# A change to a kernel

A Trainium2 kernel in raw Bass. Each change is traced through the code before it is run; then its result is given, and at the end why.

## The inputs

From the reference program:

~~~python
kernel_name = 'mk_decoder_postln_d2_seqx_r4_9d2732'
~~~

The reference program's inputs, by name, type and shape:

~~~text
x: float32 [4, 512, 256]
ctx_512: float32 [4, 1601, 128]
L0_attn_in_proj_weight: float32 [768, 256]
L0_attn_in_proj_bias: float32 [768]
L0_attn_out_proj_weight: float32 [256, 256]
L0_attn_out_proj_bias: float32 [256]
L0_xattn_Wq: float32 [256, 256]
L0_xattn_bq: float32 [256]
L0_xattn_Wk: float32 [128, 256]
L0_xattn_bk: float32 [256]
L0_xattn_Wv: float32 [128, 256]
L0_xattn_bv: float32 [256]
L0_ffn_w_router: float32 [16, 256]
L0_ffn_gate_up_proj: float32 [16, 256, 1024]
L0_ffn_down_proj: float32 [16, 512, 256]
L0_ffn_w_gate: float32 [512, 256]
L0_ffn_w_up: float32 [512, 256]
L0_ffn_w_down: float32 [256, 512]
L1_attn_wq_w: float32 [256, 256]
L1_attn_wq_b: float32 [256]
L1_attn_wk_w: float32 [256, 256]
L1_attn_wk_b: float32 [256]
L1_attn_wv_w: float32 [256, 256]
L1_attn_wv_b: float32 [256]
L1_attn_wo_w: float32 [256, 256]
L1_attn_wo_b: float32 [256]
L1_xattn_Wq: float32 [256, 256]
L1_xattn_bq: float32 [256]
L1_xattn_Wk: float32 [128, 256]
L1_xattn_bk: float32 [256]
L1_xattn_Wv: float32 [128, 256]
L1_xattn_bv: float32 [256]
L1_xattn_Wo: float32 [256, 256]
L1_xattn_bo: float32 [256]
L1_ffn_Wq: float32 [256, 256]
L1_ffn_routers: float32 [255, 256]
L1_ffn_leaf_keys: float32 [256, 256]
L1_ffn_leaf_values: float32 [256, 256]
L1_ffn_Wout_w: float32 [256, 256]
L1_ffn_Wout_b: float32 [256]
~~~

## The kernel

This version passes the check below. Parts that the changes do not touch are left out, as marked.

~~~python
from contextlib import ExitStack
import numpy as np
import concourse.bass as bass
from concourse import mybir
F32 = mybir.dt.float32
BF16 = mybir.dt.bfloat16
I32 = mybir.dt.int32
ALU = mybir.AluOpType
ACT = mybir.ActivationFunctionType
AX = mybir.AxisListType.X
P = 128
B, L, D = 4, 512, 256
N = B * L
T = N // P
TB = L // P
KD = D // P
H, HD = 16, 16
CTX, CD = 1601, 128
CT = -(-CTX // P)
E, F = 16, 512
FC = F // P
BANK = 512
EPS = 1e-5
SCALE = HD ** -0.5
G = 4
# ... lines 26 to 40 left out
def ctx_rows(kt):
    return min(P, CTX - kt * P)
class Env:
    pass
class Tail:
    def __init__(self, env, c, name, banks, tiles, kc, behind=0, inputs=True, copied=False):
        self.env, self.tiles, self.kc, self.banks, self.behind = env, tiles, kc, banks, behind
        self.tc = tc = len(tiles(0))
        self.ring = ring = TB // tc
        self.shared = banks[0] == banks[2]
        sb, sem = env.alloc(c)
        self.cT = sb(name + "_cT", [P, ring, KD, tc * P], F32) if inputs else None
        self.r = sb(name + "_r", [P, ring, tc, D], F32)
        self.st = sb(name + "_st", [P, ring, tc, 6], F32)
        self.mv = sb(name + "_mv", [P, ring, tc, 2], F32)
        self.ve = sb(name + "_ve", [P, ring, tc], F32)
        self.rstd = sb(name + "_rstd", [P, ring, tc], F32)
        self.s_cT_ps = sem(name + "_cT_ps")
        self.s_cT = sem(name + "_cT")
        self.s_proj = sem(name + "_proj")
        self.s_pr = sem(name + "_pr") if copied else None
        self.s_xb = sem(name + "_xb")
        self.s_r = sem(name + "_r")
        self.s_st = sem(name + "_st")
        self.s_mv = sem(name + "_mv")
        self.s_ve = sem(name + "_ve")
        self.s_rstd = sem(name + "_rstd")
        self.s_xn = sem(name + "_xn")
        self.s_xT_ps = sem(name + "_xT_ps")
        self.s_xT = sem(name + "_xT")
    def ps(self, which, c):
        width = 2 * BANK // self.ring
        at = self.banks[which] * BANK + c % self.ring * width
        return self.env.PS[:, at:at + width]
# ... lines 75 to 82 left out
    def turn(self, pe, ps, i, src):
        for k in range(KD):
            at = (k * self.tc + i) * P
            last = pe.transpose(ps[:, at:at + P], src[:, k * P:(k + 1) * P], self.env.ident)
        return last
    def pe_in(self, pe, c, nat, ready):
# ... lines 89 to 91 left out
        for i in range(self.tc):
            ready(i)
            last = self.turn(pe, self.ps(0, c), i, nat(i))
        last.then_inc(self.s_cT_ps, 1)
    def act_in(self, act, c):
        act.wait_ge(self.s_cT_ps, c + 1)
        self.free(act, self.s_proj, c)
        act.activation(self.cT[:, c % self.ring, :, :].rearrange("p k n -> p (k n)"), self.ps(0, c),
                       ACT.Copy).then_inc(self.s_cT, 1)
    def pe_proj(self, pe, c, w, lhs=None):
# ... lines 102 to 105 left out
        for i in range(self.tc):
            for k in range(self.kc):
                last = pe.matmul(self.ps(1, c)[:, i * D:(i + 1) * D], lhs(i, k), w(k),
                                 start=(k == 0), stop=(k == self.kc - 1))
        last.then_inc(self.s_proj, 1)
    def act_proj(self, act, c):
        act.wait_ge(self.s_proj, c + 1)
        self.free(act, self.s_xn, c)
        act.activation(self.r[:, c % self.ring, :, :].rearrange("p t n -> p (t n)"), self.ps(1, c),
                       ACT.Copy).then_inc(self.s_pr, 1)
# ... lines 116 to 123 left out
    def dve_sum(self, dve, c, biased=True):
# ... lines 125 to 128 left out
        dve.tensor_tensor(self.r[:, c % self.ring, :, :], self.ps(1, c).rearrange("p (t n) -> p t n", t=self.tc),
# ... lines 130 to 145 left out
    def dve_apply(self, dve, c):
        u = c % self.ring
        dve.wait_ge(self.s_rstd, c + 1)
        for i, t in enumerate(self.tiles(c)):
            last = dve.tensor_scalar(self.env.x[:, t, :], self.r[:, u, i, :], self.mv[:, u, i, 0:1],
                                     self.rstd[:, u, i:i + 1], ALU.subtract, ALU.mult)
# ... lines 152 to 155 left out
    def pe_out(self, pe, c):
        pe.wait_ge(self.s_xn, c + 1)
        self.free(pe, self.s_xT, c)
        for i, t in enumerate(self.tiles(c)):
            last = self.turn(pe, self.ps(2, c), i, self.env.x[:, t, :])
        last.then_inc(self.s_xT_ps, 1)
    def act_out(self, act, c):
# ... lines 163 to 165 left out
        width = self.tc * P
        for k in range(KD):
            last = act.activation(xT[:, k], self.ps(2, c)[:, k * width:(k + 1) * width].rearrange("p (t n) -> p t n", n=P),
                                  ACT.Copy)
# ... lines 170 to 180 left out
class Split:
    def __init__(self, env, c, name, width, bias, dst, slots, ring, rope=None, width_of=None):
        self.env, self.width, self.bias, self.dst, self.rope, self.ring = env, width, bias, dst, rope, ring
        self.width_of = width_of or (lambda n: width)
        self.slots = slots
        self.per = lambda n: sum(len(slot_runs(run)) for run in slots(n))
        sb, sem = env.alloc(c)
        self.rest = sb(name + "_rest", [P, ring, width], F32)
        if rope:
            self.ta = sb(name + "_ta", [P, 2, width], F32)
            self.tb = sb(name + "_tb", [P, 2, width], F32)
            self.whole = sb(name + "_whole", [P, ring, width], F32)
        self.parts = sb(name + "_parts", [P, ring, 3, width], BF16)
        self.s_full = sem(name + "_full")
        if rope:
            self.s_rot = sem(name + "_rot")
            self.s_whole = sem(name + "_whole")
        self.s_hi = sem(name + "_hi")
        self.s_rest = sem(name + "_rest")
        self.s_mid = sem(name + "_mid")
        self.s_lo = sem(name + "_lo")
        self.s_out = [sem(f"{name}_out{u}") for u in range(ring)]
    def freed(self, pe, n):
        pe.wait_ge(self.s_rot if self.rope else self.s_rest, n + 1)
    def act_hi(self, act, n, ps):
        u = n % self.ring
        if n >= self.ring:
            act.wait_ge(self.s_out[u], 16 * self.per(n) * (n // self.ring))
        if self.rope:
            act.wait_ge(self.s_whole, n + 1)
            act.activation(self.parts[:, u, 0, 0:self.width_of(n)], self.whole[:, u, :], ACT.Copy).then_inc(self.s_hi, 1)
        else:
            act.wait_ge(self.s_full, n + 1)
            act.activation(self.parts[:, u, 0, 0:self.width_of(n)], ps, ACT.Identity, bias=self.bias(n)).then_inc(self.s_hi, 1)
    def act_mid(self, act, n):
        act.wait_ge(self.s_rest, n + 1)
        act.activation(self.parts[:, n % self.ring, 1, 0:self.width_of(n)], self.rest[:, n % self.ring, 0:self.width_of(n)], ACT.Copy).then_inc(self.s_mid, 1)
    def dve_rot(self, dve, n, full, ps_a, ps_b):
        u = n % 2
        ba, bb = self.bias(n)
        dve.wait_ge(self.s_full, full)
# ... lines 222 to 225 left out
    def dve_rest(self, dve, n, ps=None):
        u = n % self.ring
        dve.wait_ge(self.s_hi, n + 1)
        if n >= self.ring:
            dve.wait_ge(self.s_lo, n - self.ring + 1)
        if self.rope:
            dve.tensor_tensor(self.rest[:, u, 0:self.width_of(n)], self.whole[:, u, :], self.parts[:, u, 0, 0:self.width_of(n)],
                              ALU.subtract).then_inc(self.s_rest, 1)
        else:
            dve.scalar_tensor_tensor(self.rest[:, u, 0:self.width_of(n)], ps, self.bias(n), self.parts[:, u, 0, 0:self.width_of(n)],
                                     ALU.add, ALU.subtract).then_inc(self.s_rest, 1)
    def pool_whole(self, pool, n):
        u = n % self.ring
        pool.wait_ge(self.s_rot, n + 1)
        if n >= self.ring:
            pool.wait_ge(self.s_rest, n - self.ring + 1)
        pool.tensor_tensor(self.whole[:, u, :], self.ta[:, n % 2, :], self.tb[:, n % 2, :], ALU.add).then_inc(self.s_whole, 1)
    def pool_lo(self, pool, n):
        u = n % self.ring
        pool.wait_ge(self.s_mid, n + 1)
        pool.tensor_tensor(self.parts[:, u, 2, 0:self.width_of(n)], self.rest[:, u, 0:self.width_of(n)], self.parts[:, u, 1, 0:self.width_of(n)],
                           ALU.subtract).then_inc(self.s_lo, 1)
    def sp_out(self, sp, n):
        sp.wait_ge(self.s_lo, n + 1)
        for dst, parts in zip(self.dst(n), self.slots(n)):
            for s0, slots, j, same in slot_runs(parts):
                src = self.parts[:, n % self.ring, j:j + (1 if same else slots), 0:self.width_of(n)]
                if same:
                    src = src.to_broadcast([P, slots, self.width_of(n)])
                to = dst if len(parts) == 1 else dst[:, s0:s0 + slots, :]
                sp.dma_start(to, src).then_inc(self.s_out[n % self.ring], 16)
# ... lines 257 to 262 stand in the diff
        sb, sem = env.alloc(c)
        self.v = sb(name + "_v", [P, 2, 4, H * VW], F32)
        self.s_zero = sem(name + "_zero")
        self.s_ones = sem(name + "_ones")
        self.s_full = sem(name + "_vfull")
        self.s_v = sem(name + "_v")
        self.s_out = [sem(f"{name}_vout{u}") for u in range(2)]
        self.sent = [0, 0]
        self.sent_before = []
        for n, (b, kts, rows) in enumerate(items):
            self.sent_before.append(self.sent[n % 2])
            self.sent[n % 2] += 16 * len(kts)
# ... lines 275 to 279 left out
    def act_copy(self, act, n, ps):
        b, kts, rows = self.items[n]
        k = len(kts)
        if n == 0:
            act.wait_ge(self.s_ones, 1)
        act.wait_ge(self.s_full, n + 1)
        if n >= 2:
            act.wait_ge(self.s_out[n % 2], self.sent_before[n])
        out = self.v[0:rows, n % 2, 0:k, :].rearrange("p k (h w) -> p (k h) w", w=VW)[:, :, 0:HD]
        act.activation(out, ps[0:rows, 0:k * D].rearrange("p (h d) -> p h d", d=HD), ACT.Copy).then_inc(self.s_v, 1)
    def sp_out(self, sp, n):
        b, kts, rows = self.items[n]
        sp.wait_ge(self.s_v, n + 1)
        for i, kt in enumerate(kts):
            sp.dma_start(self.dst[b * G:(b + 1) * G, kt * P:kt * P + rows, :].rearrange("g p n -> p g n"),
                         self.v[0:rows, n % 2, i, :].rearrange("p (g n) -> p g n", g=G)).then_inc(self.s_out[n % 2], 16)
    def sp_end(self, sp):
        for u in range(2):
            sp.wait_ge(self.s_out[u], self.sent[u])
def l0_attn(nc, env):
    w, PS = env.w, env.PS
# ... lines 301 to 318 stand in the diff
        half = sb("half", [P, 2, D], F32)
        sc = sb("sc", [P, B, B, H], F32)
        mx = sb("mx", [P, B, H], F32)
# ... lines 322 to 354 left out
        with nc.Block() as block:
            @block.sync
            def _(sp):
# ... lines 358 to 363 left out
                for b in range(B):
                    sp.dma_start(env.ctxT[:, b * CTX:(b + 1) * CTX], env.d["ctxT"][:, b * CTX:(b + 1) * CTX]).then_inc(s_c[b], 16)
                    if b == 0:
                        sp.dma_start(env.x[:, :, :], env.d["x"].rearrange("(t p) n -> p t n", p=P)).then_inc(s_x, 16)
                sp.dma_start(env.cf[:, CF_FIRST:CF], env.d["cf"][:, CF_FIRST:CF]).then_inc(s_wc, 16)
# ... lines 369 to 375 stand in the diff
            @block.tensor
            def _(pe):
# ... lines 378 to 398 left out
                def pair(p):
                    b, m = divmod(p // 2, KD)
# ... lines 401 to 408 stand in the diff
                                         env.ctxT[:, b * CTX + q:b * CTX + e], start=True, stop=True)
                    last.then_inc(keys.s_full, 1)
                    vb, kts, rows = vitems[p]
                    pe.wait_ge(s_c[vb], 16)
                    if p >= 1:
                        pe.wait_ge(val.s_v, p)
                    for j, kt in enumerate(kts):
                        last = pe.matmul(V_PS[0:rows, j * D:(j + 1) * D],
                                         env.ctxT[:, vb * CTX + kt * P:vb * CTX + kt * P + rows], w["x_wv"],
                                         start=True, stop=True)
                    last.then_inc(val.s_full, 1)
# ... lines 420 to 426 left out
                def output(c, read):
                    pe.wait_ge(s_qkv, read)
# ... lines 429 to 435 stand in the diff
                                      start=(k == 0), stop=(k == KD - 1))
                    for k in range(KD):
# ... lines 438 to 447 left out
                for c in range(TB):
# ... lines 449 to 451 left out
                    pair(4 * c)
# ... lines 453 to 458 left out
                    pair(4 * c + 1)
                    if ahead:
                        project(c + 1, 2)
                    pair(4 * c + 2)
# ... lines 463 to 466 left out
                    pair(4 * c + 3)
# ... lines 468 to 472 left out
            def _(act):
# ... lines 474 to 478 left out
                act.activation(env.cb[:, :], env.cf[:, 0:P], ACT.Copy)
                def read(c, s):
# ... lines 481 to 483 left out
                    act.activation(qkv[:, c % 2, s, :].rearrange("p (e n) -> p e n", e=2),
                                   PS[:, 0:2 * BANK].rearrange("p (e n) -> p e n", e=2)[:, :, 0:W3 // 2],
                                   ACT.Copy).then_inc(s_qkv, 1)
# ... lines 487 to 495 stand in the diff
                    ahead = c + 1 < TB
                    if ahead:
                        read(c + 1, 0)
                    pair(4 * c)
# ... lines 500 to 509 left out
                    pair(4 * c + 1)
                    if ahead:
                        read(c + 1, 2)
                    pair(4 * c + 2)
# ... lines 514 to 517 left out
                    pair(4 * c + 3)
# ... lines 519 to 521 left out
                act.activation(env.wf[:, :], W_PS[:, 0:KD * CD + 1], ACT.Copy)
                tail.act_out(act, TB - 1)
            @block.gpsimd
            def _(pool):
# ... lines 526 to 529 left out
                for i in range(0, ETILES, ZR):
                    n = min(ZR, ETILES - i)
                    pool.dma_start(env.xg[i * P:(i + n) * P, :].rearrange("(a p) n -> p a n", p=P),
# ... lines 533 to 547 stand in the diff
                steps = [0]
                def link(ins):
# ... lines 550 to 557 stand in the diff
                    for s in range(B):
                        pr = prod[:, s % 2, :, :].rearrange("p t (h d) -> p t h d", d=HD)
                        link(dve.tensor_tensor(pr, v5[:, s, :, 0:HD].unsqueeze(1).to_broadcast([P, B, H, HD]),
# ... lines 561 to 568 stand in the diff
                                      mx[:, :, :].unsqueeze(2).to_broadcast([P, B, B, H]),
                                      ALU.subtract).then_inc(s_sh, 1)
                    if c >= 1:
# ... lines 572 to 574 left out
                    link(dve.tensor_reduce(sm[:, :, :], ex[:, :, :, :].rearrange("p s t h -> p s h t"), AX, ALU.add))
                    link(dve.reciprocal(rs[:, :, :], sm[:, :, :]))
                    link(dve.tensor_tensor(ex[:, :, :, :], ex[:, :, :, :],
# ... lines 578 to 584 stand in the diff
                                              v5[:, :, :, 2 * HD:3 * HD], ALU.mult)
                        if s == B - 1:
                            m.then_inc(s_used, 1)
                            dve.wait_ge(s_used, c + 1)
                        else:
# ... lines 590 to 599 stand in the diff
                dve.memset(ones3[:, :], 1.0)
                link(dve.tensor_copy(bpart[:, 0, :], b3))
                link(dve.tensor_tensor(brow[:, 0, :], b3, bpart[:, 0, :], ALU.subtract))
                link(dve.tensor_copy(bpart[:, 1, :], brow[:, 0, :]))
                link(dve.tensor_tensor(brow[:, 1, :], brow[:, 0, :], bpart[:, 1, :], ALU.subtract))
# ... lines 605 to 616 left out
def l0_xattn(nc, env):
# ... lines 618 to 620 left out
    M_PS = PS[:, 6 * BANK:7 * BANK]
    O_PS = PS[:, 7 * BANK:8 * BANK]
    env.logits = M_PS[:, P:P + T * E]
# ... lines 624 to 629 stand in the diff
        qk = sb("qk", [P, N], F32)
        pr = sb("pr", [P, 2, CTX], F32)
        pT = sb("pT", [P, 2, CT, P], F32)
# ... lines 633 to 666 left out
        env.s_fw = sem("f_w")
        ROUNDS = ((0, 8), (8, CT))
        SPLIT = BANK // P
        bank = lambda n: PS[:, n * BANK:(n + 1) * BANK]
        with nc.Block() as block:
# ... lines 672 to 683 stand in the diff
                    for m in range(KD):
                        last = pe.matmul(bank(4 + b), wf[:, m * CD:(m + 1) * CD], env.xT[:, m, b * L:(b + 1) * L],
                                         start=(m == 0), stop=(m == KD - 1))
                    last.then_inc(s_fps, 1)
                def scores(t):
# ... lines 689 to 693 left out
                    for q in range(0, CTX, BANK):
                        e = min(q + BANK, CTX)
                        last = pe.matmul(S_PS[:, q:e], qk[:, t * P:(t + 1) * P],
                                         env.ctxT[:, b * CTX + q:b * CTX + e], start=True, stop=True)
                    last.then_inc(s_sps, 1)
                def turn(t, n):
                    k0, k1 = ROUNDS[n]
# ... lines 701 to 708 left out
                    for kt in range(k0, k1):
                        rows = ctx_rows(kt)
                        last = pe.transpose(P_PS[0:rows, (kt - k0) * P:(kt - k0 + 1) * P],
                                            pr[:, t % 2, kt * P:kt * P + rows], env.ident)
                    last.then_inc(s_pps, 1)
                def values(t):
# ... lines 715 to 723 left out
                    for n, (k0, k1) in enumerate(ROUNDS):
                        pe.wait_ge(s_pTa, 2 * t + n + 1)
                        for kt in range(k0, k1):
# ... lines 727 to 765 left out
            def _(act):
                def folded(b):
                    act.wait_ge(s_fps, b + 1)
                    act.activation(qk[:, b * L:(b + 1) * L], bank(4 + b), ACT.Identity,
                                   bias=wf[:, KD * CD:KD * CD + 1]).then_inc(s_f, 1)
                folded(0)
                folded(1)
                def turned(t, n):
# ... lines 774 to 776 left out
                    k0, k1 = ROUNDS[n]
                    last = act.activation(pT[:, t % 2, k0:k0 + SPLIT, :].rearrange("p k n -> p (k n)"),
                                          P_PS[:, 0:BANK], ACT.Copy)
                    if n == 1:
                        rows = ctx_rows(CT - 1)
                        last = act.activation(pT[0:rows, t % 2, CT - 1, :], P_PS[0:rows, BANK:BANK + P], ACT.Copy)
                    last.then_inc(s_pTa, 1)
                for t in range(T + 3):
                    if 1 <= t <= T:
                        turned(t - 1, 0)
                    if t >= 3:
# ... lines 788 to 793 stand in the diff
                        act.wait_ge(s_nb, t + 1)
                        act.activation(pr[:, t % 2, :], S_PS[:, 0:CTX], ACT.Exp, bias=nb[:, t:t + 1],
                                       accum_out=rsum[:, t:t + 1]).then_inc(s_pr, 1)
# ... lines 797 to 799 left out
                    if 1 <= t <= T:
                        act.wait_ge(s_zps, t)
                        act.activation(zT[:, (t - 1) % 2, :], M_PS[:, 0:P], ACT.Copy).then_inc(s_z, 1)
            @block.gpsimd
            def _(pool):
                pool.wait_ge(s_cq, 1)
                for t in range(T):
# ... lines 807 to 812 stand in the diff
            def _(dve):
                steps = [0]
                def link(ins):
# ... lines 816 to 824 left out
                def shift(t):
                    dve.wait_ge(s_sps, t + 1)
                    dve.tensor_reduce(mxs[:, t:t + 1], S_PS[:, 0:CTX], AX, ALU.max).then_inc(s_mx, 1)
                    dve.wait_ge(s_mx, t + 1)
                    link(dve.tensor_tensor(top[:, t:t + 1], mxs[:, t:t + 1], cq[:, t:t + 1], ALU.add))
                    dve.tensor_tensor(nb[:, t:t + 1], cq[:, t:t + 1], top[:, t:t + 1], ALU.subtract).then_inc(s_nb, 1)
                def norm(t):
# ... lines 832 to 843 left out
                    dve.tensor_scalar(env.x[:, t, :], r[:, t % 2, :], mv[:, 0:1], rstd[:, 0:1],
                                      ALU.subtract, ALU.mult).then_inc(s_xn, 1)
# ... lines 846 to 849 left out
                dve.tensor_scalar(cq[:, :], cx[:, :], crow[:, D:D + 1], None, ALU.add).then_inc(s_cq, 1)
                dve.wait_ge(s_cq, 1)
# ... lines 852 to 857 stand in the diff
                        norm(t - 2)
def l0_ffn(nc, env, hb):
    w, PS = env.w, env.PS
    R = 3
    with ExitStack() as c_:
        sb, sem = env.alloc(c_)
# ... lines 864 to 886 left out
        assert max(after_tile) < LAST
# ... lines 888 to 917 left out
        with ExitStack() as c2:
            sb2, sem2 = env.alloc(c2)
# ... lines 920 to 957 left out
            with nc.Block() as block:
# ... lines 959 to 1041 left out
                def _(act):
                    def turn(j, u):
# ... lines 1044 to 1046 left out
                        act.activation(xtT[:, u, :, :].rearrange("p k n -> p (k n)"), T_PS[:, 0:D], ACT.Copy).then_inc(s_t, 1)
# ... lines 1048 to 1082 left out
                def _(dve):
# ... lines 1084 to 1123 left out
                    link(dve.tensor_tensor(st[:, :], end, nt[:, :], ALU.subtract))
# ... lines 1125 to 1153 left out
def combine_and_prepare(nc, env, hT, xs, slot, hb):
# ... lines 1155 to 1162 left out
    with ExitStack() as c_:
        _, sem = env.alloc(c_)
        tail = Tail(env, c_, "t2", (0, 0, 2), PAIR_TILES, FC, inputs=False)
# ... lines 1166 to 1168 left out
        def bias(n):
# ... lines 1170 to 1175 left out
        val = Values(env, c_, "sv", [(b, tuple(range(TB)), P) for b in range(B)], env.vs)
        sp_ = Split(env, c_, "sqk", L, bias, dst, lambda n: [(part,) for part in SLOTS[blocks[n][1]]], 4,
                    rope=lambda n: (env.cos, env.sin_neg if blocks[n][2] == 0 else env.sin))
        pair = lambda item: PS[:, (4 + 2 * (item % 2)) * BANK:(6 + 2 * (item % 2)) * BANK]
        item_of = lambda n: 3 * (n // 4) + n % 4 // KD
        def item_free(pe, item):
            b, what = divmod(item - 2, 3)
            if b >= 0:
                pe.wait_ge(val.s_v, b + 1) if what == 2 else sp_.freed(pe, 4 * b + KD * what + 1)
        def store(sp, n):
            if n % 4 == 3:
                val.sp_out(sp, n // 4)
            sp_.sp_out(sp, n)
        with nc.Block() as block:
# ... lines 1190 to 1211 left out
            def _(pe):
                for c in range(STEPS):
# ... lines 1214 to 1218 left out
                    for n in blocks_at(c):
# ... lines 1220 to 1226 left out
                        last.then_inc(sp_.s_full, 1)
                        if n % 4 == 3:
# ... lines 1229 to 1234 left out
                            last.then_inc(val.s_full, 1)
# ... lines 1236 to 1250 left out
            def _(dve):
                for c in range(STEPS):
# ... lines 1253 to 1262 left out
                    for n in blocks_at(c):
                        m = blocks[n][2]
                        ps = pair(item_of(n))
# ... lines 1266 to 1281 left out
class LaterKeys:
    def __init__(self, split, val, store, late, rest):
        self.split, self.val, self.store, self.late, self.rest = split, val, store, late, rest
    def landed(self, engine, b):
        engine.wait_ge(self.val.s_out[b % 2], 16 * TB * (b // 2 + 1))
# ... lines 1287 to 1289 left out
class HeadBuffers:
    RING = 3
    def __init__(self, env, c, name, NK, causal, qp, kp, vp, Q=None):
        self.NK, self.causal, self.qp, self.kp, self.vp = NK, causal, qp, kp, vp
        self.LOADS = 4 + (4 if causal else 4 * PROD)
        self.ring = self.RING
        sb, _ = env.alloc(c)
        self.K = sb(name + "_K", [P, self.RING, G * NK], BF16)
        self.Q = Q if Q is not None else sb(name + "_Q", [P, self.RING, G, L], BF16)
    def grow(self, env, c, name, ring):
        sb, sem = env.alloc(c)
# ... lines 1301 to 1323 left out
    def load_k(self, sp, g, u):
        for half in range(2):
            for odd in range(2):
                at, to = base(odd), place(0, half)
                if self.causal:
                    sp.dma_start(self.k(u)[at:at + HALF, to:to + G // 2, :],
                                 self.kp(g, half)[:, odd:G:2, :]).then_inc(self.s_kq[u], 16)
                else:
                    for j, part in enumerate(K_PARTS[half]):
                        sp.dma_start(self.k(u)[at + j:at + HALF:PROD, to:to + G // 2, :],
                                     self.kp(g, part)[:, odd:G:2, :]).then_inc(self.s_kq[u], 16)
class LaterQueries:
    def __init__(self, env, tail, split):
        self.env, self.tail, self.split = env, tail, split
    def ps(self, n):
        return self.env.PS[:, n % 4 * BANK:(n % 4 + 1) * BANK]
    def project(self, pe, n, out, ks=range(KD)):
        env, (b, m) = self.env, divmod(n, KD)
# ... lines 1342 to 1345 left out
        if k == KD - 1:
            last.then_inc(self.split.s_full, 1)
    def stored(self, engine):
        self.split.sp_end(engine, B * KD)
def heads_loop(nc, env, name, hb, OT, keys=None, queries=None):
    PS = env.PS
    NK, causal = hb.NK, hb.causal
    R = 5 if causal else hb.RING
    KT = -(-NK // P)
    PAIRS = KT * G // 2
# ... lines 1356 to 1386 left out
    with ExitStack() as c:
        sb, sem = env.alloc(c)
# ... lines 1389 to 1416 left out
        with nc.Block() as block:
            @block.sync
            def _(sp):
# ... lines 1420 to 1425 left out
                def reload(g, u):
                    sp.wait_ge(s_2, g * PAIRS + PAIRS)
# ... lines 1428 to 1452 left out
            def _(pool):
# ... lines 1454 to 1464 left out
                def triangle(g, kt):
                    pool.wait_ge(s_exp, g * PAIRS + (kt + 1) * (G // 2))
# ... lines 1467 to 1481 left out
                pool.wait_ge(keys.split.s_lo, keys.rest[-1] + 1)
# ... lines 1483 to 1491 left out
            def _(pe):
# ... lines 1493 to 1495 left out
                def unit(g, u, n, first):
# ... lines 1497 to 1507 left out
                    else:
                        width = (qt + 1) * P if causal else BANK
# ... lines 1510 to 1518 left out
                def scores(g, u, kt, h, first):
# ... lines 1520 to 1522 left out
                    if g or p >= 2:
                        pe.wait_ge(s_exp, g * PAIRS + (p - 1))
                    r = rows(kt)
                    w_ = L - q0(kt)
# ... lines 1527 to 1534 left out
                def values(g, u, kt, first):
# ... lines 1536 to 1541 left out
                    else:
                        pe.wait_ge(s_exp, g * PAIRS + (kt + 1) * (G // 2))
# ... lines 1544 to 1586 left out
            def _(act):
                def output(g):
                    act.wait_ge(s_pv, g * KT + (PR + KT))
                    act.activation(OT[:, g:g + 1, :].rearrange("p g n -> p (g n)"), O_PS, ACT.Copy).then_inc(s_ot, 1)
                def group(g, u, before):
                    for kt in range(KT):
                        act.wait_ge(s_pv, g * KT + (kt + 1))
                        r = rows(kt)
                        w_ = L - q0(kt)
                        for h in range(0, G, 2):
                            p = (kt * G + h) // 2
                            act.wait_ge(s_2, g * PAIRS + (p + 1))
# ... lines 1599 to 1604 left out
                if causal:
# ... lines 1606 to 1609 left out
                    act.wait_ge(keys.split.s_lo, keys.rest[-1] + 1)
# ... lines 1611 to 1622 left out
            def _(dve):
                def unit(g, n):
# ... lines 1625 to 1631 left out
                    elif causal:
                        k1 = (qt + 1) * P
                        dve.tensor_tensor_reduce(src[:, 0:k1], src[:, 0:k1], env.later[:, L - k1:L], 1.0, -3e38,
# ... lines 1635 to 1647 left out
                def low(g):
                    dve.wait_ge(s_step, g + 1)
                    dve.scalar_tensor_tensor(mh[:, :, 1, :], by(g), -1.0, mh[:, :, 0, :], ALU.mult, ALU.subtract).then_inc(s_mh, 1)
# ... lines 1651 to 1653 left out
                for g in range(GROUPS):
                    for n in range(U):
                        unit(g, n)
                        if causal and (g, n) in rest_after:
                            keys.split.dve_rest(dve, rest_after[g, n])
                        if not causal and not g and n in split_after:
                            queries.split.dve_rest(dve, split_after[n], queries.ps(split_after[n]))
# ... lines 1661 to 1673 left out
def heads_tail(nc, env, name, OT, wo, bo, bv, hb=None):
# ... lines 1675 to 1678 left out
    with ExitStack() as c_:
        sb, sem = env.alloc(c_)
        tail = Tail(env, c_, name, (2, 4, 2), PAIR_TILES, KD, behind=3)
        if queries:
            sp_ = Split(env, c_, "xq", L, lambda n: w["x_bq"][:, n % KD:n % KD + 1],
# ... lines 1684 to 1699 left out
        with nc.Block() as block:
            @block.tensor
            def _(pe):
# ... lines 1703 to 1710 left out
                def query_block(n):
                    if n >= 2:
                        sp_.freed(pe, n - 2)
# ... lines 1714 to 1734 left out
            def _(act):
                for c in range(STEPS):
                    for n in blocks_at(c):
                        sp_.act_hi(act, n, Q_PS(n))
# ... lines 1739 to 1742 left out
                    for n in blocks_at(c):
                        sp_.act_mid(act, n)
            @block.gpsimd
            def _(pool):
                pool.wait_ge(s_bias, 1)
                for c in range(STEPS):
# ... lines 1749 to 1756 left out
                    for n in blocks_at(c):
                        sp_.pool_lo(pool, n)
            @block.vector
            def _(dve):
# ... lines 1761 to 1772 left out
                for c in range(STEPS):
# ... lines 1774 to 1781 left out
                    for n in blocks_at(c):
                        sp_.dve_rest(dve, n, Q_PS(n))
            if queries:
                @block.sync
                def _(sp):
                    def keys(g):
                        sp.wait_ge(s_ones, 2 * g + 2)
                        hb.load_k(sp, g, g)
                    keys(0)
                    for dst, src in env.loads["d"]:
                        sp.dma_start(dst, src).then_inc(s_wd, 16)
                    keys(1)
                    for n in range(KD):
                        sp_.sp_out(sp, n)
                    sp_.sp_end(sp, KD)
                    hb.load_q(sp, 0, 0)
                    for n in range(KD, 2 * KD):
                        sp_.sp_out(sp, n)
                    sp.wait_ge(s_wd, 16 * len(env.loads["d"]))
    return later if queries else None
def l1_tree(nc, env):
# ... lines 1803 to 1807 left out
    with ExitStack() as c_:
        sb, sem = env.alloc(c_)
        tail = Tail(env, c_, "t5", (2, 4, 6), PAIR_TILES, KD)
# ... lines 1811 to 1821 left out
        s_out = sem("d_out")
        with nc.Block() as block:
            @block.tensor
            def _(pe):
                for n, (a, b_, width) in enumerate((("d_wq", "d_rT", NG), ("d_lvT", "d_woT", D))):
                    for m in range(KD):
                        for k in range(KD):
                            last = pe.matmul(PS[:, n * BANK + m * M:n * BANK + m * M + width], w[a][:, k, m * P:(m + 1) * P],
                                             w[b_][:, k, 0:width], start=(k == 0), stop=(k == KD - 1))
# ... lines 1831 to 1851 left out
            def _(act):
                act.wait_ge(s_wps, 1)
                act.activation(wr[:, :, 0:NG], PS[:, 0:KD * M].rearrange("p (k n) -> p k n", k=KD)[:, :, 0:NG],
                               ACT.Copy).then_inc(s_w, 1)
                act.wait_ge(s_wps, 2)
                act.activation(lw[:, :, :], PS[:, BANK:BANK + KD * D].rearrange("p (k n) -> p k n", k=KD),
                               ACT.Copy).then_inc(s_w, 1)
# ... lines 1859 to 1908 left out
            def _(sp):
                for c in range(CHUNKS):
                    sp.wait_ge(tail.s_xn, c + 1)
                    sp.dma_start(env.d["out"][c * TC * P:(c + 1) * TC * P, :].rearrange("(t p) n -> p t n", p=P),
                                 env.x[:, c * TC:(c + 1) * TC, :]).then_inc(s_out, 16)
                sp.wait_ge(s_out, 16 * CHUNKS)
# ... lines 1915 to 1925 left out
COLS = {"x_bk": "a", "c0_bq": "c", "c0_bk": "c", "s_bq": "1", "s_bk": "1", "x_bq": "1", "s_bv": "1", "x_bv": "1"}
def build(nc, d):
    env = Env()
    env.d = d
    with ExitStack() as ctx:
        layer_sems = []
        def alloc(c):
            def sb(name, shape, dt):
                return c.enter_context(nc.sbuf_tensor(name, shape, dt))
            def sem(name, keep=False):
                handle = nc.alloc_semaphore(name)
                if not keep:
                    layer_sems.append(handle)
                return handle
            return sb, sem
# ... lines 1941 to 1951 left out
                nc.release_semaphore(handle)
            layer_sems.clear()
# ... lines 1954 to 1959 stand in the diff
        env.ks = scratch("ks", (B * D * len(SLOTS["k"]), L), BF16)
        env.qs = scratch("qs", (B * D * len(SLOTS["q"]), L), BF16)
        env.vs = scratch("vs", (GROUPS, L, G * VW), F32)
        env.xg = scratch("xg", (ETILES * P, D), F32)
        env.yg = scratch("yg", (ETILES * P, D), F32)
        env.xg_t = env.xg.rearrange("(j p) n -> j p n", p=P)
        env.yg_t = env.yg.rearrange("(j p) n -> j p n", p=P)
        env.gu_t, env.dn_t = d["f_gu"], d["f_dn"]
        psum = ctx.enter_context(nc.psum_tensor("psum", [P, 8 * BANK], F32))
        env.PS = psum[:, :]
        env.x = sb("x_sb", [P, T, D], F32)
        env.xT = sb("xT_sb", [P, KD, N], F32)
        env.cf = sb("cf_sb", [P, CF], F32)
        env.cb = sb("cb_sb", [P, P], BF16)
        mh = sb("mhalf", [P, TB], F32)
        env.mhalf = mh[:, :]
        at = 0
        parts = []
        for n in (P, P, P, E, E, ETILES, L, L, L, L):
            parts.append(env.cf[:, at:at + n])
            at += n
        env.ident, env.tri, env.ones, env.iota16, env.thr16, env.iota32, env.cos, env.sin, env.sin_neg, env.later = parts
        env.identb = env.cb[:, :]
        env.w, env.loads = {}, {"a": [], "c": [], "f": [], "1": [], "d": []}
        def weights(layer, c, region=None):
            sbw, _ = alloc(c)
# ... lines 1986 to 2016 left out
        with ExitStack() as c0:
            sbc, _ = alloc(c0)
            ctxT_sb = sbc("ctxT_sb", [CD, B * CTX], F32)
# ... lines 2020 to 2029 left out
        kx_part = lambda g, j: env.kx.rearrange("(g h d) j n -> j g d h n", g=GROUPS, d=HD)[j][g]
# ... lines 2031 to 2036 left out
        with ExitStack() as c1:
            sb1, _ = alloc(c1)
            OT = sb1("OT", [P, GROUPS, L], F32)
            heads_loop(nc, env, "sa", sa, OT, keys=later_keys)
            with ExitStack() as c2:
                xa = HeadBuffers(env, c2, "xa", CTX, False, stacks(env.qx), kx_part, env.vx, Q=sa.Q)
# ... lines 2043 to 2054 left out
    put(np.eye(P, dtype=np.float32))
# ... lines 2056 to 2068 left out
def kernel(**inputs):
# ... lines 2070 to 2076 left out
    arrays = {
        "x": c(a["x"].reshape(N, D)), "xT": c(a["x"].reshape(N, D).T), "ctx": c(a["ctx_512"]),
        "ctxT": c(a["ctx_512"].reshape(B * CTX, CD).T), "cf": cf,
# ... lines 2080 to 2089 left out
        "x_bk": cols(a["L1_xattn_bk"]), "x_wv": c(a["L1_xattn_Wv"]), "x_bv": cols(a["L1_xattn_bv"]),
# ... lines 2091 to 2102 left out
~~~

## The check

Each version is built for the chip and then run in the instruction-level simulator with its race detector on. The run must end, and the outputs must be finite and agree with the reference within bounds. A version can fail by a data race, a semaphore race, a deadlock, NaN or inf, wrong values, a read of memory that it has not written, or a refusal by the build. The simulator fills memory that was never written with NaN and refuses most reads of bytes that still belong to an earlier tile. The race detector takes semaphore waits and drains, with what follows from them, as order. Queue order serves between TensorE's matmuls and transposes, except in the row-tile case below; on another engine it does not order a compute instruction's write after an earlier compute instruction's read, whatever the distance. It also counts as data races, when nothing orders them, two engines on one PSUM bank and 32-partition quadrant, reads included; two matmuls from different row tiles of one tiling mode into one bank and quadrant; and two Pool instructions in which different Q7 cores both read or both write the same 16 partitions, the cores being counted from each operand's start partition. A wait on an engine's compute instruction covers its earlier compute instructions. Most reads of SBUF or PSUM bytes last written under another tensor's name are refused, padding included.

## Change 1, to the kernel above

~~~diff
--- before.py
+++ after.py
@@ -257,6 +257,86 @@
     def sp_end(self, sp, blocks):
         for u in range(self.ring):
             sp.wait_ge(self.s_out[u], 16 * self.per(u) * ((blocks - u + self.ring - 1) // self.ring))
+class WholeKeys:
+    KH = -(-CTX // 2)
+    PIECES = 2 * B * KD
+    def __init__(self, env, c):
+        self.env = env
+        sb, sem = env.alloc(c)
+        self.k = sb("kw_k", [P, 2, self.KH], F32)
+        self.s_full = sem("kw_full")
+        self.s_k = sem("kw_k")
+        self.s_out = [sem(f"kw_out{u}") for u in range(2)]
+    @classmethod
+    def cut(cls, n):
+        return n % 2 * cls.KH, min(n % 2 * cls.KH + cls.KH, CTX)
+    @classmethod
+    def width(cls, n):
+        return cls.cut(n)[1] - cls.cut(n)[0]
+    @classmethod
+    def home(cls, env, n):
+        k0, k1 = cls.cut(n)
+        return env.kw[n // 2 * P:(n // 2 + 1) * P, k0:k1]
+    def act_copy(self, act, n, ps, bias):
+        u = n % 2
+        act.wait_ge(self.s_full, n + 1)
+        if n >= 2:
+            act.wait_ge(self.s_out[u], 16 * (n // 2))
+        act.activation(self.k[:, u, 0:self.width(n)], ps, ACT.Identity, bias=bias).then_inc(self.s_k, 1)
+    def sp_out(self, sp, n):
+        sp.wait_ge(self.s_k, n + 1)
+        sp.dma_start(self.home(self.env, n), self.k[:, n % 2, 0:self.width(n)]).then_inc(self.s_out[n % 2], 16)
+    def sp_end(self, sp):
+        for u in range(2):
+            sp.wait_ge(self.s_out[u], 16 * self.PIECES // 2)
+class KeyParts:
+    def __init__(self, env, c):
+        self.env = env
+        sb, sem = env.alloc(c)
+        KH = WholeKeys.KH
+        self.whole = sb("kp_whole", [P, 2, KH], F32)
+        self.rest = sb("kp_rest", [P, 2, KH], F32)
+        self.parts = sb("kp_parts", [P, 2, 3, KH], BF16)
+        self.s_in = [sem(f"kp_in{u}") for u in range(2)]
+        self.s_hi = sem("kp_hi")
+        self.s_rest = sem("kp_rest")
+        self.s_mid = sem("kp_mid")
+        self.s_lo = sem("kp_lo")
+        self.s_out = [sem(f"kp_out{u}") for u in range(2)]
+    def sp_load(self, sp, n):
+        if n >= 2:
+            sp.wait_ge(self.s_rest, n - 1)
+        sp.dma_start(self.whole[:, n % 2, 0:WholeKeys.width(n)], WholeKeys.home(self.env, n)).then_inc(self.s_in[n % 2], 16)
+    def act_hi(self, act, n):
+        u, w_ = n % 2, WholeKeys.width(n)
+        act.wait_ge(self.s_in[u], 16 * (n // 2 + 1))
+        if n >= 2:
+            act.wait_ge(self.s_out[u], 16 * (n // 2))
+        act.activation(self.parts[:, u, 0, 0:w_], self.whole[:, u, 0:w_], ACT.Copy).then_inc(self.s_hi, 1)
+    def dve_rest(self, dve, n):
+        u, w_ = n % 2, WholeKeys.width(n)
+        dve.wait_ge(self.s_hi, n + 1)
+        if n >= 2:
+            dve.wait_ge(self.s_lo, n - 1)
+        dve.tensor_tensor(self.rest[:, u, 0:w_], self.whole[:, u, 0:w_], self.parts[:, u, 0, 0:w_],
+                          ALU.subtract).then_inc(self.s_rest, 1)
+    def act_mid(self, act, n):
+        u, w_ = n % 2, WholeKeys.width(n)
+        act.wait_ge(self.s_rest, n + 1)
+        act.activation(self.parts[:, u, 1, 0:w_], self.rest[:, u, 0:w_], ACT.Copy).then_inc(self.s_mid, 1)
+    def pool_lo(self, pool, n):
+        u, w_ = n % 2, WholeKeys.width(n)
+        pool.wait_ge(self.s_mid, n + 1)
+        pool.tensor_tensor(self.parts[:, u, 2, 0:w_], self.rest[:, u, 0:w_], self.parts[:, u, 1, 0:w_],
+                           ALU.subtract).then_inc(self.s_lo, 1)
+    def sp_out(self, sp, n):
+        k0, k1 = WholeKeys.cut(n)
+        sp.wait_ge(self.s_lo, n + 1)
+        sp.dma_start(self.env.kx[n // 2 * P:(n // 2 + 1) * P, :, k0:k1],
+                     self.parts[:, n % 2, :, 0:k1 - k0]).then_inc(self.s_out[n % 2], 16)
+    def sp_end(self, sp):
+        for u in range(2):
+            sp.wait_ge(self.s_out[u], 16 * WholeKeys.PIECES // 2)
 class Values:
     def __init__(self, env, c, name, items, dst):
         self.env, self.items, self.dst = env, items, dst
@@ -301,18 +381,14 @@
     W3 = 3 * D
     tiles = lambda c: [s * TB + c for s in range(B)]
     PAIRS = 4 * TB
-    KH = -(-CTX // 2)
-    kcut = lambda p: (p % 2 * KH, min(p % 2 * KH + KH, CTX))
     vitems = [(b, kts, ctx_rows(kts[-1])) for b in range(B) for kts in ((0, 1, 2, 3), (4, 5, 6, 7), (8, 9, 10, 11), (12,))]
-    assert PAIRS == len(vitems) == 2 * B * KD
+    assert PAIRS == len(vitems) == WholeKeys.PIECES
     V_PS = PS[:, 4 * BANK:6 * BANK]
     K_PS = PS[:, 6 * BANK:8 * BANK]
     with ExitStack() as c_:
         sb, sem = env.alloc(c_)
         tail = Tail(env, c_, "t0", (2, 0, 2), tiles, KD, copied=True)
-        keys = Split(env, c_, "xk", KH, lambda p: w["x_bk"][:, p // 2 % KD:p // 2 % KD + 1],
-                     lambda p: [env.kx[p // 2 * P:(p // 2 + 1) * P, :, kcut(p)[0]:kcut(p)[1]]], lambda p: [range(3)], 2,
-                     width_of=lambda p: kcut(p)[1] - kcut(p)[0])
+        keys = WholeKeys(env, c_)
         val = Values(env, c_, "xv", vitems, env.vx)
         qkv = sb("qkv", [P, 2, B, W3], F32)
         prod = sb("prod", [P, 2, B, D], F32)
@@ -369,7 +445,7 @@
                 for p in range(PAIRS):
                     keys.sp_out(sp, p)
                     val.sp_out(sp, p)
-                keys.sp_end(sp, PAIRS)
+                keys.sp_end(sp)
                 val.sp_end(sp)
                 sp.wait_ge(s_wc, 16 * (len(env.loads["c"]) + 1))
                 sp.wait_ge(s_zd, 16 * -(-ETILES // ZR))
@@ -401,8 +477,8 @@
                     if p % (2 * KD) == 0:
                         pe.wait_ge(s_c[b], 16)
                     if p >= 1:
-                        keys.freed(pe, p - 1)
-                    k0, k1 = kcut(p)
+                        pe.wait_ge(keys.s_k, p)
+                    k0, k1 = WholeKeys.cut(p)
                     for q in range(k0, k1, BANK):
                         e = min(q + BANK, k1)
                         last = pe.matmul(K_PS[:, q - k0:e - k0], w["x_wk"][:, m * P:(m + 1) * P],
@@ -429,7 +505,7 @@
                     tail.pe_proj(pe, c, lambda k: w["a0_out"][:, k, :])
                 def matrices():
                     pe.wait_ge(s_wc, LOADS_C)
-                    keys.freed(pe, PAIRS - 1)
+                    pe.wait_ge(keys.s_k, PAIRS)
                     for m in range(KD):
                         for k in range(KD):
                             pe.matmul(W_PS[:, m * CD:(m + 1) * CD], w["c0_wqT"][:, k, m * P:(m + 1) * P], w["c0_wkT"][:, k, :],
@@ -487,9 +563,8 @@
                 def pair(p):
                     if p == 0:
                         act.wait_ge(s_wa, 16 * (len(env.loads["a"]) - 2))
-                    keys.act_hi(act, p, K_PS[:, 0:kcut(p)[1] - kcut(p)[0]])
+                    keys.act_copy(act, p, K_PS[:, 0:WholeKeys.width(p)], w["x_bk"][:, p // 2 % KD:p // 2 % KD + 1])
                     val.act_copy(act, p, V_PS)
-                    keys.act_mid(act, p)
                 for s in range(B):
                     read(0, s)
                 for c in range(TB):
@@ -533,15 +608,10 @@
                                    zt[:, :].unsqueeze(1).to_broadcast([P, n, D])).then_inc(s_zd, 16)
                 pool.wait_ge(s_wa, 16 * (len(env.loads["a"]) - 2))
                 pool.wait_ge(s_x, 16)
-                def pair(p):
-                    keys.pool_lo(pool, p)
                 for c in range(TB):
                     tail.pool_residual(pool, c, lambda t: w["a0_bout"])
-                    pair(4 * c)
                     if c >= 1:
                         tail.pool_rstd(pool, c - 1)
-                    for j in range(1, 4):
-                        pair(4 * c + j)
                 tail.pool_rstd(pool, TB - 1)
             @block.vector
             def _(dve):
@@ -550,8 +620,6 @@
                     steps[0] += 1
                     ins.then_inc(s_dve, 1)
                     dve.wait_ge(s_dve, steps[0])
-                def pair(p):
-                    keys.dve_rest(dve, p, K_PS[:, 0:kcut(p)[1] - kcut(p)[0]])
                 def attend(c):
                     v5 = qkv[:, c % 2, :, :].rearrange("p s (h n) -> p s h n", n=3 * HD)
                     dve.wait_ge(s_qkv, B * (c + 1))
@@ -561,8 +629,6 @@
                                                v5[:, :, :, HD:2 * HD], ALU.mult))
                         last = dve.tensor_reduce(sc[:, s, :, :].rearrange("p t h -> p (t h)"),
                                                  prod[:, s % 2, :, :].rearrange("p t (h d) -> p (t h) d", d=HD), AX, ALU.add)
-                        if s == 1:
-                            pair(4 * c)
                     link(last)
                     link(dve.tensor_reduce(mx[:, :, :], sc[:, :, :, :].rearrange("p s t h -> p s h t"), AX, ALU.max))
                     dve.tensor_tensor(sc[:, :, :, :], sc[:, :, :, :],
@@ -578,7 +644,6 @@
                                            rs[:, :, :].unsqueeze(2).to_broadcast([P, B, B, H]), ALU.mult))
                     if c >= 2:
                         dve.wait_ge(tail.s_cT_ps, c - 1)
-                    pair(4 * c + 1)
                     for s in range(B):
                         pr = prod[:, s % 2, :, :].rearrange("p t (h d) -> p t h d", d=HD)
                         m = dve.tensor_tensor(pr, ex[:, s, :, :].unsqueeze(3).to_broadcast([P, B, H, HD]),
@@ -590,10 +655,7 @@
                             link(m)
                         link(dve.tensor_tensor(half[:, :, :], prod[:, s % 2, 0:2, :], prod[:, s % 2, 2:4, :], ALU.add))
                         last = dve.tensor_tensor(cx[:, c % 2, s, :], half[:, 0, :], half[:, 1, :], ALU.add)
-                        if s == 2:
-                            pair(4 * c + 2)
                     last.then_inc(s_cx, 1)
-                    pair(4 * c + 3)
                 b3 = w["a0_bin"]
                 dve.wait_ge(s_w0, 16 * 2)
                 dve.wait_ge(s_const, 16)
@@ -624,6 +686,10 @@
     with ExitStack() as c_:
         sb, sem = env.alloc(c_)
         ctx_sb = sb("ctx_sb", [P, B, CT, CD], F32)
+        kp = KeyParts(env, c_)
+        PIECES = WholeKeys.PIECES
+        pieces_at = lambda t: (t - 1,) if 1 <= t <= PIECES else ()
+        assert PIECES <= T
         wf, crow = env.wf, env.crow
         byc = sb("byc", [P, T, D], F32)
         cx = sb("cx0", [P, T], F32)
@@ -672,12 +738,19 @@
             @block.sync
             def _(sp):
                 full = (CT - 1) * P
+                for n in range(2):
+                    kp.sp_load(sp, n)
                 for b in range(B):
                     sp.dma_start(ctx_sb[:, b, 0:CT - 1, :],
                                  env.d["ctx"][b, 0:full, :].rearrange("(k p) n -> p k n", p=P)).then_inc(s_c[b], 16)
                     sp.dma_start(ctx_sb[0:ctx_rows(CT - 1), b, CT - 1, :], env.d["ctx"][b, full:CTX, :]).then_inc(s_c[b], 16)
                 for dst, src in env.loads["f"]:
                     sp.dma_start(dst, src).then_inc(env.s_fw, 16)
+                for n in range(PIECES):
+                    if n + 2 < PIECES:
+                        kp.sp_load(sp, n + 2)
+                    kp.sp_out(sp, n)
+                kp.sp_end(sp)
             @block.tensor
             def _(pe):
                 def fold(b):
@@ -788,6 +861,10 @@
                         act.wait_ge(s_xps, t - 2)
                         act.activation(env.xT[:, :, (t - 3) * P:(t - 2) * P],
                                        O_PS[:, D:2 * D].rearrange("p (k n) -> p k n", k=KD), ACT.Copy).then_inc(s_xT, 1)
+                    for n in pieces_at(t):
+                        kp.act_hi(act, n)
+                    for n in pieces_at(t - 1):
+                        kp.act_mid(act, n)
                     if 1 <= t <= T:
                         turned(t - 1, 1)
                     if t < T:
@@ -807,6 +884,8 @@
                     last = pool.tensor_tensor(env.x[:, t, :], env.x[:, t, :], w["c0_bv"], ALU.add)
                 last.then_inc(s_xb, 1)
                 for t in range(T):
+                    for n in pieces_at(t + 1):
+                        kp.pool_lo(pool, n)
                     pool.wait_ge(s_ve, t + 1)
                     pool.tensor_tensor(rstd[:, :], ve[:, :], env.mhalf[:, 0:1], ALU.pow).then_inc(s_rstd, 1)
             @block.vector
@@ -852,6 +931,8 @@
                 for t in range(T + 2):
                     if 1 <= t <= T:
                         turned(t - 1)
+                    for n in pieces_at(t - 1):
+                        kp.dve_rest(dve, n)
                     if t < T:
                         shift(t)
                     if t >= 2:
@@ -1954,6 +2035,7 @@
         env.alloc, env.next_layer = alloc, next_layer
         sb, sem = alloc(ctx)
         scratch = lambda name, shape, dt: nc.dram_tensor(name, shape, dt, kind="Internal").ap()
+        env.kw = scratch("kw", (B * D, CTX), F32)
         env.kx = scratch("kx", (B * D, 3, CTX), BF16)
         env.qx = scratch("qx", (2, B * H * HALF, L), BF16)
         env.vx = scratch("vx", (GROUPS, CTX, G * VW), F32)
~~~

### Trace

1. Hunks in order.
- New class `WholeKeys`: SBUF `kw_k` [P,2,801] F32, sems `kw_full`, `kw_k`, `kw_out0/1`, DRAM `kw`.
- New class `KeyParts`: `kp_whole`, `kp_rest` (F32) and `kp_parts` (BF16, 3 planes), eight sems, output to `kx`.
- `l0_attn`: `keys` becomes `WholeKeys`; `sp_end` loses an argument; PE waits on `keys.s_k` in `pair` and `matrices`; Act uses `act_copy` and drops `act_mid`; Pool drops `pool_lo`; DVE drops four `dve_rest` calls.
- `l0_xattn`: allocates `kp`; SP gets two early loads and a piece loop; Act gets `act_hi`/`act_mid`; Pool gets `pool_lo`; DVE gets `dve_rest`.
- `build`: `env.kw` in DRAM, (B*D, CTX) F32.

2. Shapes. KH = 801, PIECES = 2*4*2 = 16, T = 16, so both asserts hold. Even pieces cut 0..801 (width 801), odd pieces 801..1601 (width 800). `K_PS` is banks 6 and 7, 1024 columns; the PE loop writes [0,512) and [512,801), one bank each. `act_copy` reads exactly `width(p)` columns, all written. `home` for n=15 is rows 896..1023 of 1024, in bounds.

3. K_PS reuse. Is the bank free when PE writes piece p? PE waits `keys.s_k >= p`, reached by the copy of piece p-1. The old second reader, DVE's `scalar_tensor_tensor`, is gone, so Act is the only reader. The old wait reached Act's `act_hi` through DVE; the new one names the Act instruction at the same queue place, so PE's knowledge of Act is kept. `matrices` waits `s_k >= 16`, the last copy.

4. `kw_k` slots. Copy of piece 2 waits `s_out[0] >= 16`, piece 0's full DMA. Piece 15 waits `s_out[1] >= 112`, seven DMAs (1..13). The DMA of n+2 needs `s_k`, hence the previous DMA's completion, so one DMA per semaphore is in flight. `sp_end`: 16*16//2 = 128 = 8*16. Correct.

5. Removed DVE waits in `l0_attn`. Each `dve_rest` waited on `s_hi` and `s_lo`. Did `attend` lean on them?
- `prod`: the reduce of s=0 reads `prod[0]`; the write at s=2 follows `link` of s=1's multiply, which covers that reduce.
- `half`: the add into `cx` at s=2 reads it unlinked; the next `m` (s=3) is followed by `dve.wait_ge(s_used, c + 1)`, which covers it before `half` is rewritten.
- `cx[:, c % 2]`: the PE read of c-2 is closed by `dve.wait_ge(tail.s_cT_ps, c - 1)`.
- `sc` and `ex`: the shift increments `s_sh` after the previous turn's `s_used` wait. The wait on the Exp is in lines left out.

6. Removed Act wait on `s_rest`. `read(c+1, s)` rewrites the qkv slot last read by `attend(c-1)`. The guard is in lines 481 to 483, left out; `s_used` is incremented exactly at the last read of `v5`. The removed `act_mid` reached only its `dve_rest`. For example, `act_mid(4c-1)` covered the end of `attend(c-1)`, but `read(c+1,0)` also follows Act's Exp of c-1 and the printed `s_used` is a dedicated semaphore. No printed line shows a hazard left open.

7. Removed Pool waits. Pool now runs residual(c), then rstd(c-1). Tail ring is TB//4 = 1. rstd(c-1) overwrites what `dve_apply(c-2)` read; `pool_rstd` is in omitted lines, yet it must take the value of `s_ve`, which DVE signals after that apply. Residuals write different x tiles per c. Pool's lost knowledge of Act concerns only the key parts.

8. `kw` across layers: SP waits for all 128 increments in each slot before its block ends, and the first `sp_load` is issued later by the same SP. DMA order on a queue would not prove that the `kw` stores have landed before the load reads them, as the Trainium skill's DMA page says; the completion wait does.

9. `KeyParts` loads. `sp_load(n+2)` waits `s_rest >= n+1`: `dve_rest(n)`, which itself waited `s_hi >= n+1`. Both readers of `whole[u]` are finished, and load n has landed since `act_hi(n)` waited for 16*(n//2+1). So `s_in[u]` has one DMA in flight: n=2 waits 32, n=15 waits 128.

10. Slots of `rest` and `parts`.
- `dve_rest(n)` overwrites `rest[u]`; it waits `s_lo >= n-1`, `pool_lo(n-2)`, which waited `s_mid >= n-1`, so Act's read is covered too.
- `act_hi(n)` overwrites plane 0 after `s_out[u] >= 16*(n//2)`; that DMA followed `s_lo`, hence `dve_rest(n-2)`.
- `act_mid(n)` comes after `act_hi(n)` on Act, so the same wait holds. `pool_lo(n)` gets it through `s_mid`.
- `sp_out(n)` waits `s_lo >= n+1`, which carries hi and mid.

11. Loop coverage. Act: hi(n) at t=n+1 (1..16), mid(n) at t=n+2 (2..17), loop to 18. DVE: rest(n) at t=n+2 (2..17), loop `range(T + 2)` to 17. Pool: lo(n) at t=n (0..15). All 16 pieces run everywhere.

12. Can Act's new `act_mid(t-2)` deadlock? It needs DVE's rest(t-2) in DVE's trip t, after `turned(t-1)` and norm(t-3). Act has all of round 1 in its own `turned`: columns 0..512 plus tile 12. That leaves DVE the second half of round 0, tiles 4..7. Act already passed round 0 of t-1, and for t>=3 already waited `s_xps >= t-2`, which needs norm(t-3). So DVE reaches rest(t-2) without Act's later work. Trip t=2: rest(0) needs hi(0) from Act's t=1. Trip t=17: no `turned`; norm(14) precedes, and Act waits `s_xps >= 15` anyway.

13. Pool in that ring: lo(t) needs mid(t) in Act trip t+2, which needs rest(t), placed before norm(t) in DVE trip t+2; only then does norm(t) wait for rstd(t). If rest stood after norm there would be a cycle; `kp.dve_rest` precedes `norm(t - 2)`. The wait `s_lo >= n-1` needs lo(n-2) in Pool trip n-2, after rstd(n-3), given by norm(n-3) in DVE trip n-1. Closed.

14. SP in that ring: load(15) is issued after out(12) and rest(13), the latter in DVE trip 15; hi(15) is in Act trip 16. hi(15) also needs out(13), after lo(13) in Pool trip 13. The f loads are issued before the piece loop, so they are not held. Ends with both slots at 128.

15. Legality and space. Pool touches SBUF only, fp32 and bf16 in, bf16 out, as the old `pool_lo`; all operands start at partition 0. Both DVE inputs start in quadrant 0. Space in `l0_xattn` grows 6408+6408+9612 = 22428 bytes. Printed large tensors: 26624 (ctx) + 16384 (byc) + 8192 + 12808 + 13312 + 25616 (ctxT) + 32768 (x, xT) + about 10000 (cf), about 146 KB; with `kp` about 168 KB, leaving some 40 KB under the roughly 208 KiB usable for small weights. The full total cannot be formed. A tensor and a semaphore both called `kp_rest` repeat what `Split` does with its `_rest`; DRAM `kw` and SBUF `kw_k` differ.

16. Values: `whole` is fp32 ps+bias; hi, mid, lo split it as before. `kx` is first read by the layer-1 cross attention, after `kp.sp_end`.

17. Forecast: no fault found. The riskiest addition is the Act/DVE/Pool ring in `l0_xattn`, closed by `dve_rest` standing before `norm(t - 2)` and Act's earlier `s_xps` wait. Remaining doubt lies in omitted lines and the space total. It should pass.

Verdict before the run: it passes the check (chance of passing: 84 in 100).

### Result

The version passed the check. It also gave the right result on a Trainium2 chip.

## Why change 1 passed

A near version deadlocked:

~~~text
DeadlockException: Deadlock detected!
simulate(): machine quiescent with 46 timeline(s) still parked — deadlock:
  core 0 I-1122: parked on SemWait { wait: SyncWait { sync_type: semaphore, id: 154, ant_name: Some("kp_lo"), wait_mode: sem_ge_imm, wait_value: Some(1), wait_reg: None }, receive_overhead_ns: 0 }
  core 0 I-1270: parked on SemWait { wait: SyncWait { sync_type: semaphore, id: 169, ant_name: Some("c0_pTa"), wait_mode: sem_ge_imm, wait_value: Some(4), wait_reg: None }, receive_overhead_ns: 29 }
[cut]
~~~

From that version to this one:

~~~diff
--- before.py
+++ after.py
@@ -689,5 +689,5 @@
         kp = KeyParts(env, c_)
         PIECES = WholeKeys.PIECES
-        pieces_at = lambda t: (0, 1) if t == 1 else (t,) if 2 <= t < PIECES else ()
+        pieces_at = lambda t: (t - 1,) if 1 <= t <= PIECES else ()
         assert PIECES <= T
         wf, crow = env.wf, env.crow
~~~

The tightest place is the Act queue in `l0_xattn`. In each trip `kp.act_hi` for `pieces_at(t)` stands before `kp.act_mid` for `pieces_at(t - 1)`, and `act_hi(n)` waits for `s_out[u]` of piece n-2. That output needs `pool_lo(n-2)`, which needs `act_mid(n-2)`.

Here `pieces_at` gives `(t - 1,)`. So hi(n) is in trip n+1 and mid(n-2) in trip n, one trip earlier: hi(2) is in trip 3, mid(0) in trip 2.

The near version had `(0, 1) if t == 1 else (t,)`. Its Act trip 2 issues hi(2) before mid(0). hi(2) waits for `kp_out0` >= 16; SP's `sp_out(0)` waits for `s_lo` >= 1; `pool_lo(0)` waits for `s_mid` >= 1; mid(0) is queued behind hi(2).

The message fits. The wait on `kp_lo` for 1 is likely SP's `sp_out(0)`. The wait on `c0_pTa` for 4 is likely PE's `values(1)`, since the fourth increment is Act's `turned(1, 1)`, placed after the pieces in trip 2. The other parked timelines are cut.

The rule comes from the code: with two slots, one in-order queue must issue mid(n-2) before it blocks on hi(n). The right result on the chip is reported.

The trace in hindsight. The forecast was right. Step 14 touches the deciding ring, "hi(15) also needs out(13), after lo(13) in Pool trip 13", but stops short of mid(13) in Act trip 15, before hi(15) in trip 16. Steps 11 and 10 hold the remaining facts: the trip numbers and the `s_out` wait. Steps 12 and 13 close other rings soundly, and step 17 ranks `dve_rest` before `norm(t - 2)` as riskiest; a version with that order swapped is not run. Steps 5, 6 and 7 rested partly on left-out lines, step 7 with a guess ("it must take the value of `s_ve`"), and step 15 could not form the space total. The result settles these doubts for this version: the build found space, and the check found no race.

To carry over. When a staged pipeline with a two-slot ring is spread over loop trips, check on the in-order queue that issues several stages that any later stage of piece n-2 that the slot wait of piece n needs comes before that wait, starting with the first reuse.
